# A change to a kernel

A Trainium2 kernel in raw Bass. Each change is traced through the code before it is run; then its result is given, and at the end why.

## The inputs

From the reference program:

~~~python
kernel_name = 'mk_prb_d1_jaxref_r4_0e6463'
~~~

The reference program's inputs, by name, type and shape:

~~~text
L0_attn_x: float32 [4, 2048, 256]
L0_attn_Wq: float32 [256, 256]
L0_attn_Wk: float32 [256, 256]
L0_attn_Wv: float32 [256, 256]
L0_attn_Wo: float32 [256, 256]
L0_ffn_w_gate: float32 [704, 256]
L0_ffn_w_up: float32 [704, 256]
L0_ffn_w_down: float32 [256, 704]
~~~

## The kernel

This version passes the check below. Parts that the changes do not touch are left out, as marked.

~~~python
from contextlib import ExitStack
import numpy as np
import concourse.bass as bass
from concourse import mybir
from concourse.bass import ds
ALU = mybir.AluOpType
ACT = mybir.ActivationFunctionType
F32 = mybir.dt.float32
I32 = mybir.dt.int32
BF16 = mybir.dt.bfloat16
AX = mybir.AxisListType
P = 128
BATCH, SEQ, DIM, HEADS, INNER = 4, 2048, 256, 16, 704
HEAD = DIM // HEADS
KT = DIM // P
GROUP = 512
GT = GROUP // P
TILES = BATCH * SEQ // P
GROUPS = BATCH * SEQ // GROUP
HG = 4
HGS = HEADS // HG
GU = 2 * INNER
IT = -(-INNER // P)
FP4_BLOCK = 16
FP4_DOWN = 1.0 - 2.0 ** -21
LN_EPS = 1e-5
MASK = -3.0e38
PARTS = 3
TERMS_Q = (0, 1, 2, 0, 1, 0)
TERMS_K = (0, 0, 0, 1, 1, 2)
TERMS = len(TERMS_Q)
ROWS = TERMS * HEAD
ROWS_M = ROWS + PARTS
VW = 2 * HEAD
QB = SEQ // GROUP
KB = SEQ // P
ITERS = HGS * BATCH
OUTW = HG * HEAD
OT = GT * OUTW
class Chain:
    def __init__(self, eng, sem):
        self.eng, self.sem, self.base, self.n = eng, sem, 0, 0
    def enter(self, base):
        self.base, self.n = base, 0
# ... lines 45 to 48 left out
def await_on(sp, passed, sem, value):
    sp.wait_ge(sem, value)
    sp.sem_inc(passed, 1)
def fp4(nc, link, src, out, amax, scale, inv, scaled, magic):
    shape = [src.shape[0], src.shape[1] // FP4_BLOCK, FP4_BLOCK]
    def blocks(ap):
        return ap.rearrange("p (n b) -> p n b", b=FP4_BLOCK)
    def spread(ap):
        return ap.unsqueeze(2).broadcast_to(shape)
    link(nc.vector.tensor_reduce(amax, blocks(src), AX.X, ALU.max, apply_absolute_value=True))
# ... lines 59 to 68 left out
def norm_ffn_qkv(nc, d, x_all, woT, identf):
    with ExitStack() as ctx:
        def sb(name, shape, dtype=F32):
            return ctx.enter_context(nc.sbuf_tensor(name, shape, dtype))
        def sem(name):
            return ctx.enter_context(nc.semaphore(name))
        gu = ctx.enter_context(nc.psum_tensor("gu", [P, 2, 3 * 512], F32))
        misc = ctx.enter_context(nc.psum_tensor("misc", [P, 2, 512], F32))
# ... lines 77 to 93 left out
        scale = sb("scale", [P, 64])
# ... lines 95 to 134 left out
        sp_passed = sem("sp_passed1")
# ... lines 136 to 141 left out
        BANK_JOBS = len(job_no) // 2
        assert len(job_no) % 2 == 0
        w_jobs = [("gu", k, r) for k in range(KT) for r in (0, 4, 8)] + [("down", i, 0) for i in (0, 2, 4, 5)]
        def wait_full(eng, g, job):
            n = job_no[job]
            eng.wait_ge(bank_full[n % 2], g * BANK_JOBS + n // 2 + 1)
# ... lines 148 to 151 left out
        def _(sp):
            sp.dma_start(wgu_raw, d["w_gu"].rearrange("(r p) k -> p r k", p=P)).then_inc(w_loaded, 16)
            sp.dma_start(wd_raw[:], d["w_down"].rearrange("(r p) k -> p r k", p=P)).then_inc(w_loaded, 16)
            sp.dma_start(identf[:], d["identf"]).then_inc(w_loaded, 16)
            sp.dma_start(wqkvT[:], d["wqkvT"].rearrange("(t p) n -> p t n", p=P)).then_inc(w_loaded, 16)
            sp.dma_start(woT[:], d["woT"].rearrange("(t p) n -> p t n", p=P)).then_inc(w_loaded, 16)
            xr = d["x"].rearrange("(t p) k -> p t k", p=P)
            for g in range(GROUPS):
                sp.dma_start(x_all[:, g * GT:(g + 1) * GT, :], xr[:, g * GT:(g + 1) * GT, :]).then_inc(x_loaded, 16)
            with sp.Fori(0, GROUPS) as g:
                await_on(sp, sp_passed, rope_ready, g + 1)
                sp.dma_start(cs[:, 0, :], d["cos"][:, ds(g * GROUP, GROUP)]).then_inc(cs_loaded, 16)
                sp.dma_start(cs[:, 1, :], d["sin"][:, ds(g * GROUP, GROUP)]).then_inc(cs_loaded, 16)
                for p, (ready, start) in enumerate(((part1_ready, 0), (part2_ready, 0), (part3_ready, 1))):
                    await_on(sp, sp_passed, ready, g + 1 + start)
                    for half in range(2):
                        for f in range(4):
                            dst = d["qkp"][p, f // 2, 2 * (f % 2) + half, ds(g, 1)].rearrange("a r c -> (a r) c")
                            sp.dma_start(dst, parts[64 * half:64 * half + 64, p, f, :]).then_inc(parts_stored, 16)
                for t in (GT - 2, GT - 1):
                    wait_taken(sp, g, ("v", t))
                    sp.sem_inc(sp_passed, 1)
                sp.dma_start(d["vscr"][:, ds(g, 1)].rearrange("h g p c -> p (h g) c"),
                             vt[:].rearrange("p h t a b -> p h (t a b)")).then_inc(v_stored, 16)
            await_on(sp, sp_passed, parts_stored, GROUPS * PARTS * 8 * 16 + 1)
            await_on(sp, sp_passed, v_stored, GROUPS * 16 + 1)
# ... lines 178 to 245 left out
        def _(act):
            for n, (kind, a, r0) in enumerate(w_jobs):
                act.wait_ge(w_turned, n + 1)
                if kind == "gu":
                    w = min(4, GU // P - r0) * P
                    nc.scalar.copy(wguT[:, a, r0 * P:r0 * P + w], misc[:, n % 2, 0:w]).then_inc(w_taken[n % 2], 1)
                elif a < 4:
                    nc.scalar.copy(wdT[:, a:a + 2, :], misc[:, n % 2, :].rearrange("p (a b) -> p a b", a=2)
                                   ).then_inc(w_taken[n % 2], 1)
                else:
                    w = min(P, INNER - a * P)
                    nc.scalar.copy(wdT[0:w, a, :], misc[0:w, n % 2, 0:DIM]).then_inc(w_taken[n % 2], 1)
            act.wait_ge(var_ready, 1)
            nc.scalar.activation(std[:], var[:], ACT.Sqrt).then_inc(std_ready, 1)
            def norm(g, t):
                nc.scalar.activation(xn[:, t, :], x_all[:, ds(g * GT + t, 1), :].rearrange("p a b -> p (a b)"),
                                     ACT.Identity, scale=rstd[:, ds(g * GT + t, 1)],
                                     bias=nmr[:, ds(g * GT + t, 1)]).then_inc(xn_ready, 1)
            act.wait_ge(ln_ready, 1)
            for t in range(GT):
                norm(0, t)
            def group(g, more):
                for kind, t in kinds:
                    if kind == "down":
                        continue
                    if kind == "gu":
                        act.wait_ge(gu_full, g * GT + t + 1)
                        nc.scalar.activation(silu[:, t % 2, :], gu[:, t % 2, 0:INNER], ACT.Silu).then_inc(silu_ready, 1)
                        if t == 1 and more:
                            wait_full(act, g, ("x", GT - 1))
                            for u in range(GT):
                                norm(g + 1, u)
                        continue
                    n = job_no[kind, t]
                    bank = misc[:, n % 2, :]
                    wait_full(act, g, (kind, t))
                    if kind == "x":
                        dst, src = xT[:, :, t * P:(t + 1) * P], bank.rearrange("p (k c) -> p k c", c=P)
                    elif kind == "qk":
                        if t == 0:
                            act.wait_ge(rest_ready, g + 1)
                        dst, src = raw[:, t, :], bank
                    elif kind == "v":
                        if t == 0:
                            act.wait_ge(v_stored, g * 16 + 1)
                        dst = vt[:, :, t, :, 0:HEAD]
                        src = bank[:, 0:DIM].rearrange("p (g h e) -> p g h e", g=HGS, h=HG)
                    elif kind == "h0":
                        dst, src = hT[:, t % 2, 0:4, :], bank.rearrange("p (k c) -> p k c", c=P)
                    else:
                        dst = hT[:, t % 2, 4:IT, :]
                        src = bank[:, 0:(IT - 4) * P].rearrange("p (k c) -> p k c", c=P)
                    nc.scalar.copy(dst, src).then_inc(bank_free[n % 2], 1)
            with act.Fori(0, GROUPS - 1) as g:
                group(g, True)
            group(GROUPS - 1, False)
        @block.gpsimd
        def _(pool):
            nc.gpsimd.memset(vt[:], 1.0).then_inc(pads_set, 1)
            for s, n in ((bank_free[0], 1), (bank_free[1], 1), (gu_free, 2), (rope_ready, 1), (rest_ready, 1),
                         (part3_ready, 1), (parts_stored, 1), (v_stored, 1)):
                pool.sem_inc(s, n)
            wide = [P, 4, GROUP]
            with pool.Fori(0, GROUPS) as g:
                pool.wait_ge(turn_ready, g + 1)
                pool.wait_ge(cs_loaded, g * 32 + 32)
                nc.gpsimd.tensor_tensor(raw[:], raw[:], cs[:, 0, :].unsqueeze(1).broadcast_to(wide),
                                        ALU.mult).then_inc(pool_chain, 1)
                nc.gpsimd.tensor_tensor(turned[:], turned[:], cs[:, 1, :].unsqueeze(1).broadcast_to(wide),
                                        ALU.mult).then_inc(pool_chain, 1)
                pool.wait_ge(pool_chain, g * 2 + 2)
                nc.gpsimd.tensor_tensor(raw[:], raw[:], turned[:], ALU.add).then_inc(rope_ready, 1)
                pool.wait_ge(part1_ready, g + 1)
                nc.gpsimd.tensor_tensor(turned[:], raw[:], parts[:, 0, :, :], ALU.subtract).then_inc(rest_ready, 1)
                pool.wait_ge(part2_ready, g + 1)
                nc.gpsimd.tensor_tensor(parts[:, 2, :, :], turned[:], parts[:, 1, :, :],
                                        ALU.subtract).then_inc(part3_ready, 1)
        @block.vector
        def _(dve):
# ... lines 325 to 371 left out
            def add_down(g, t):
                n = job_no["down", t]
                wait_full(dve, g, ("down", t))
                xt = x_all[:, ds(g * GT + t, 1), :].rearrange("p a b -> p (a b)")
                nc.vector.tensor_tensor(xt, misc[:, n % 2, 0:DIM], xt, ALU.add).then_inc(bank_free[n % 2], 1)
            quantise_x(0)
            first = link.n
            per_group = FP4_LINKS * (GT + 1)
            def group(g, more):
                link.enter(g * per_group + first)
                wait_taken(dve, g, ("qk", 2))
# ... lines 383 to 385 left out
                nc.vector.stream_shuffle(turned[:].rearrange("p a b -> p (a b)"), raw[:].rearrange("p a b -> p (a b)"),
                                         [i ^ (HEAD // 2) for i in range(32)]).then_inc(turn_ready, 1)
                hidden(g, 0)
                hidden(g, 1)
# ... lines 390 to 406 left out
def attention_plan():
    tiles, n = [], 0
    for qb in range(QB):
        for j in range(GT):
            for c in range(qb):
                for h in range(HG):
                    tiles.append(("tile", n, qb, j, c, h, 1, GROUP))
                    n += 1
            heads = (4, 2, 1, 1)[j]
            for h in range(0, HG, heads):
                tiles.append(("tile", n, qb, j, qb, h, heads, (j + 1) * P))
                n += 1
        tiles.append(("top", qb))
    events, rows, since = [], [], 0
    for t in tiles:
        events.append(t)
        if t[0] == "top":
            rows += [("row", t[1], j) for j in range(GT)]
            since = 0
        else:
            since += 1
            if rows and since >= 3:
                events.append(rows.pop(0))
    steps = [(qb, kb, kb - 4 * qb if kb >= 4 * qb else None) for qb in range(QB) for kb in range(4 * qb + 4)]
    weight = [GT if j is None else GT - j for _, _, j in steps]
    total, wait = sum(weight), sum(weight[:4])
    plan, done, at, out = [], 0, 0, []
    for n, (qb, kb, j) in enumerate(steps):
        plan.append(("scores", n, qb, kb, j))
        if n:
            plan.append(("weigh", n - 1, *steps[n - 1]))
        plan += out
        out = [("out", qb - 1)] if kb == 0 and n else []
        done += weight[n]
        upto = len(events) * max(0, done - wait) // (total - wait)
        plan += events[at:upto]
        at = upto
    plan += [("weigh", n, *steps[n])] + rows + [("out", QB - 1)]
    return plan, len(steps), sum(t[0] == "tile" for t in tiles)
def attention(nc, d, identf):
    plan, STEPS, MAX_TILES = attention_plan()
    assert MAX_TILES % 2 == 0
    PAIRS = 2 * STEPS
    ROW_JOBS = QB * GT
    last_step = {e[2]: e[1] for e in plan if e[0] == "scores"}
    first_tile = {}
    for e in plan:
        if e[0] == "tile":
            first_tile.setdefault(e[2], e[1])
    last_tile = {e[2]: e[1] for e in plan if e[0] == "tile"}
    with ExitStack() as ctx:
        def sb(name, shape, dtype=F32):
            return ctx.enter_context(nc.sbuf_tensor(name, shape, dtype))
        def sem(name):
            return ctx.enter_context(nc.semaphore(name))
        score = ctx.enter_context(nc.psum_tensor("score", [P, 4, GROUP], F32))
        acc = ctx.enter_context(nc.psum_tensor("acc", [P, GROUP], F32))
        tile = ctx.enter_context(nc.psum_tensor("tile", [P, 2, GROUP], F32))
        side = ctx.enter_context(nc.psum_tensor("side", [P, GROUP], F32))
        qs = [sb(f"qs{i}", [P, HG, SEQ], BF16) for i in range(2)]
        ks = [sb(f"ks{i}", [P, HG, SEQ], BF16) for i in range(2)]
        vs = [sb(f"vs{i}", [P, QB, GT, HG, VW]) for i in range(2)]
        prob = sb("prob", [P, 4, 2, GROUP])
        top = sb("top", [P, GT, HG, QB])
        topm = sb("topm", [P, GT * HG])
        rest = sb("rest", [P, GT * HG])
        top_parts = sb("top_parts", [P, QB, GT * HG, PARTS], BF16)
        acc_sb = sb("acc_sb", [P, GROUP])
        recip = sb("recip", [P, GT * HG])
        ot = sb("ot", [P, 2, GT * HG, HEAD])
        identb = sb("identb", [P, P], BF16)
        masks_f = sb("masks_f", [P, 2, P])
        masks = sb("masks_b", [P, 2, P], BF16)
        masks_loaded = sem("masks_loaded")
        consts_ready = sem("consts_ready")
        q_loaded = [[sem(f"q_loaded{i}_{c}") for c in range(QB)] for i in range(2)]
        k_loaded = [[sem(f"k_loaded{i}_{c}") for c in range(QB)] for i in range(2)]
        v_loaded = [sem("v_loaded0"), sem("v_loaded1")]
        scores_ready = sem("scores_ready")
        probs_ready = sem("probs_ready")
        pv_done = sem("pv_done")
        acc_taken = sem("acc_taken")
        tile_full = sem("tile_full")
        tile_taken = sem("tile_taken")
        dve_links = sem("dve_links")
        top_ready = sem("top_ready")
        row_full = sem("row_full")
        row_taken = sem("row_taken")
        out_full = sem("out_full")
        out_ready = sem("out_ready")
        out_stored = [sem("out_stored0"), sem("out_stored1")]
        sp_passed = sem("sp_passed2")
        block = ctx.enter_context(nc.Block())
        @block.sync
        def _(sp):
            sp.dma_start(masks_f[:], d["masks"].rearrange("m p c -> p m c")).then_inc(masks_loaded, 16)
            def stack(buf, which, terms, it, c, loaded):
                for n, part in enumerate(terms):
                    src = d["qkp"][part, which].rearrange("h g r c -> (h g) r c")[ds(it * QB + c, 1)]
                    sp.dma_start(buf[n * HEAD:(n + 1) * HEAD, :, c * GROUP:(c + 1) * GROUP],
                                 src.rearrange("a (h e) c -> e (a h) c", e=HEAD)).then_inc(loaded, 16)
            def v_load(par, it):
                src = d["vscr"].rearrange("h g p c -> (h g) p c")[ds(it * QB, QB)]
                sp.dma_start(vs[par][:].rearrange("p g t h e -> p g (t h e)"),
                             src.rearrange("g p c -> p g c")).then_inc(v_loaded[par], 16)
            for it in range(2):
                for c in range(QB):
                    stack(qs[it], 0, TERMS_Q, it, c, q_loaded[it][c])
                    stack(ks[it], 1, TERMS_K, it, c, k_loaded[it][c])
                v_load(it, it)
            def store(it, qb):
                await_on(sp, sp_passed, out_ready, it * QB + qb + 1)
                dst = d["oscr"].rearrange("h g p c -> (h g) p c")[ds(it * QB + qb, 1)]
                sp.dma_start(dst.rearrange("a p c -> (a p) c"),
                             ot[:, qb % 2].rearrange("p t e -> p (t e)")).then_inc(out_stored[qb % 2], 16)
            def iteration(it, par, more):
                for qb in range(QB):
                    if more:
                        await_on(sp, sp_passed, scores_ready, it * PAIRS + 2 * last_step[qb] + 2)
                        stack(qs[par], 0, TERMS_Q, it + 2, qb, q_loaded[par][qb])
                    if qb:
                        store(it, qb - 1)
                if more:
                    for c in range(QB):
                        stack(ks[par], 1, TERMS_K, it + 2, c, k_loaded[par][c])
                    await_on(sp, sp_passed, pv_done, it * STEPS + STEPS + 2)
                    v_load(par, it + 2)
                store(it, QB - 1)
            with sp.Fori(0, ITERS // 2 - 1) as i:
                iteration(i * 2, 0, True)
                iteration(i * 2 + 1, 1, True)
            iteration(ITERS - 2, 0, False)
            iteration(ITERS - 1, 1, False)
            await_on(sp, sp_passed, out_stored[0], ITERS * QB // 2 * 16 + 1)
            await_on(sp, sp_passed, out_stored[1], ITERS * QB // 2 * 16 + 1)
        @block.tensor
        def _(pe):
            pe.wait_ge(consts_ready, 4)
            def max_tile(it, i, par, e):
                _, n, qb, j, c, h0, heads, width = e
                if first_tile[qb] == n:
                    pe.wait_ge(q_loaded[par][qb], i * (TERMS * 16) + TERMS * 16)
                    pe.wait_ge(k_loaded[par][qb], i * (TERMS * 16) + TERMS * 16)
                pe.wait_ge(tile_taken, it * MAX_TILES + n + 1)
                q0, k0 = (GT * qb + j) * P, c * GROUP
                for h in range(heads):
                    mm = nc.tensor.matmul(tile[:, n % 2, h * width:(h + 1) * width],
                                          qs[par][0:ROWS, h0 + h, q0:q0 + P], ks[par][0:ROWS, h0 + h, k0:k0 + width],
                                          start=(h == 0), stop=True, skip_group_check=True)
                if c == qb:
                    for h in range(heads):
                        mm = nc.tensor.matmul(tile[:, n % 2, (h + 1) * width - P:(h + 1) * width], identb[:],
                                              masks[:, 0, :], start=False, stop=True, skip_group_check=True)
                mm.then_inc(tile_full, 1)
            def side_free(it, before):
                if before[0] == "row":
                    pe.wait_ge(row_taken, (it + 1) * ROW_JOBS + GT * before[1] + before[2] + 1)
                else:
                    pe.wait_ge(acc_taken, it * QB + before[1] + 2)
                    pe.wait_ge(out_ready, it * QB + before[1] + 1)
            def max_row(it, qb, j):
                pe.wait_ge(top_ready, it * QB + qb + 1)
                for h in range(HG):
                    mm = nc.tensor.matmul(side[ROWS:ROWS_M, h * P:(h + 1) * P], top_parts[:, qb, j * HG + h, :],
                                          identb[:], start=True, stop=True)
                mm.then_inc(row_full, 1)
            def scores(it, par, e):
                _, n, qb, kb, j = e
                if kb == 0:
                    pe.wait_ge(row_taken, it * ROW_JOBS + GT * (qb + 1))
                off = 0 if j is None else j * P
                width = GROUP - off
                for pair in range(2):
                    k = 2 * n + pair
                    pe.wait_ge(probs_ready, it * PAIRS + k + 1)
                    for u in range(2):
                        h = 2 * pair + u
                        bank = score[:, 2 * (k % 2) + u, :]
                        mm = nc.tensor.matmul(bank[:, 0:width], ks[par][0:ROWS_M, h, kb * P:(kb + 1) * P],
                                              qs[par][0:ROWS_M, h, qb * GROUP + off:(qb + 1) * GROUP],
                                              start=True, stop=True)
                        if j is not None:
                            mm = nc.tensor.matmul(bank[:, 0:P], identb[:], masks[:, 1, :], start=False, stop=True,
                                                  skip_group_check=True)
                    mm.then_inc(scores_ready, 1)
            def weigh(it, i, par, e):
                _, n, qb, kb, j = e
                if n == 0:
                    pe.wait_ge(v_loaded[par], i * 16 + 16)
                if kb == 0:
                    pe.wait_ge(acc_taken, it * QB + qb + 1)
                pe.wait_ge(probs_ready, it * PAIRS + 2 * n + 2 + 2)
                off = 0 if j is None else j * P
                for h in range(HG):
                    mm = nc.tensor.matmul(acc[h * VW:(h + 1) * VW, off:GROUP], vs[par][:, kb // GT, kb % GT, h, :],
                                          prob[:, (2 * n + h // 2) % 4, h % 2, 0:GROUP - off],
                                          start=(kb == 0), stop=True, skip_group_check=True)
                mm.then_inc(pv_done, 1)
            def out_turn(it, qb):
                pe.wait_ge(acc_taken, it * QB + qb + 2)
                for t in range(GT):
                    mm = nc.tensor.transpose(side[:, t * P:(t + 1) * P], acc_sb[:, t * P:(t + 1) * P], identf[:])
                mm.then_inc(out_full, 1)
            before = None
            for e in plan:
# ... lines 612 to 616 left out
                    max_row(0, e[1], e[2])
                    before = e
            def iteration(it, i, par, more):
                before = ("row", -1, GT - 1)
                for e in plan:
                    if e[0] == "scores":
                        scores(it, par, e)
                    elif e[0] == "weigh":
                        weigh(it, i, par, e)
                    elif e[0] == "out":
                        side_free(it, before)
                        out_turn(it, e[1])
                        before = e
                    elif more and e[0] == "tile":
                        max_tile(it + 1, i + par, 1 - par, e)
                    elif more and e[0] == "row":
                        side_free(it, before)
                        max_row(it + 1, e[1], e[2])
                        before = e
                pe.wait_ge(out_ready, it * QB + QB)
            with pe.Fori(0, ITERS // 2 - 1) as i:
                iteration(i * 2, i, 0, True)
                iteration(i * 2 + 1, i, 1, True)
            iteration(ITERS - 2, ITERS // 2 - 1, 0, True)
            iteration(ITERS - 1, ITERS // 2 - 1, 1, False)
        @block.scalar
        def _(act):
            def exponentials(it, e):
                _, n, qb, kb, j = e
                width = GROUP if j is None else GROUP - j * P
                act.wait_ge(pv_done, it * STEPS + n + 1)
                for pair in range(2):
                    k = 2 * n + pair
                    act.wait_ge(scores_ready, it * PAIRS + k + 1)
                    nc.scalar.activation(prob[:, k % 4, :, 0:width], score[:, 2 * (k % 2):2 * (k % 2) + 2, 0:width],
                                         ACT.Exp, scale=HEAD ** -0.5).then_inc(probs_ready, 1)
            def take_acc(it, e):
                act.wait_ge(pv_done, it * STEPS + e[1] + 1 + 2)
                nc.scalar.copy(acc_sb[:], acc[:]).then_inc(acc_taken, 1)
            def take_row(it, par, qb, j):
                act.wait_ge(row_full, it * ROW_JOBS + GT * qb + j + 1)
                q0 = (GT * qb + j) * P
                nc.scalar.copy(qs[par][ROWS:ROWS_M, :, q0:q0 + P],
                               side[ROWS:ROWS_M, :].rearrange("p (h q) -> p h q", h=HG)).then_inc(row_taken, 1)
            for e in plan:
                if e[0] == "row":
                    take_row(0, 0, e[1], e[2])
            def iteration(it, par, more):
                for e in plan:
                    if e[0] == "scores":
                        exponentials(it, e)
                    elif e[0] == "weigh" and e[1] == last_step[e[2]]:
                        take_acc(it, e)
                    elif more and e[0] == "row":
                        take_row(it + 1, 1 - par, e[1], e[2])
            with act.Fori(0, ITERS // 2 - 1) as i:
                iteration(i * 2, 0, True)
                iteration(i * 2 + 1, 1, True)
            iteration(ITERS - 2, 0, True)
            iteration(ITERS - 1, 1, False)
        @block.gpsimd
        def _(pool):
            for s, n in ((probs_ready, 2), (pv_done, 2), (acc_taken, 1), (tile_taken, 2), (out_stored[0], 1),
                         (out_stored[1], 1)):
                pool.sem_inc(s, n)
            for par in range(2):
                nc.gpsimd.memset(ks[par][ROWS:P, :, :], 1.0).then_inc(consts_ready, 1)
        @block.vector
        def _(dve):
            link = Chain(dve, dve_links)
            TOP_LINKS, OUT_LINKS = 4 * QB, QB
            nc.vector.tensor_copy(identb[:], identf[:]).then_inc(consts_ready, 1)
            dve.wait_ge(masks_loaded, 16)
            nc.vector.tensor_copy(masks[:], masks_f[:]).then_inc(consts_ready, 1)
            def reduce_tile(it, e):
                _, n, qb, j, c, h0, heads, width = e
                dve.wait_ge(tile_full, it * MAX_TILES + n + 1)
                nc.vector.tensor_reduce(top[:, j, h0:h0 + heads, c],
                                        tile[:, n % 2, 0:heads * width].rearrange("p (h k) -> p h k", h=heads),
                                        AX.X, ALU.max).then_inc(tile_taken, 1)
            def maxima(it, qb):
                dve.wait_ge(tile_taken, it * MAX_TILES + last_tile[qb] + 1 + 2)
                part = top_parts[:, qb]
                link(nc.vector.tensor_reduce(topm[:], top[:, :, :, 0:qb + 1].rearrange("p j h c -> p (j h) c"),
                                             AX.X, ALU.max, negate=True))
                link(nc.vector.tensor_copy(part[:, :, 0], topm[:]))
                link(nc.vector.tensor_tensor(rest[:], topm[:], part[:, :, 0], ALU.subtract))
                link(nc.vector.tensor_copy(part[:, :, 1], rest[:]))
                nc.vector.tensor_tensor(part[:, :, 2], rest[:], part[:, :, 1], ALU.subtract).then_inc(top_ready, 1)
            def normalise(it, qb):
                dve.wait_ge(out_full, it * QB + qb + 1)
                sums = side[:].rearrange("p (t e) -> p t e", e=VW)
                link(nc.vector.reciprocal(recip[:], sums[:, :, HEAD]))
                dve.wait_ge(out_stored[qb % 2], it * (QB // 2 * 16) + qb // 2 * 16 + 1)
                nc.vector.tensor_tensor(ot[:, qb % 2], sums[:, :, 0:HEAD],
                                        recip[:].unsqueeze(2).broadcast_to([P, GT * HG, HEAD]),
                                        ALU.mult).then_inc(out_ready, 1)
            for e in plan:
                if e[0] == "tile":
                    reduce_tile(0, e)
                elif e[0] == "top":
                    maxima(0, e[1])
            def iteration(it, more):
                link.enter(it * (TOP_LINKS + OUT_LINKS) + TOP_LINKS)
                for e in plan:
                    if e[0] == "out":
                        normalise(it, e[1])
                    elif more and e[0] == "tile":
                        reduce_tile(it + 1, e)
                    elif more and e[0] == "top":
                        maxima(it + 1, e[1])
                assert link.n == OUT_LINKS + TOP_LINKS * more
            with dve.Fori(0, ITERS // 2 - 1) as i:
                iteration(i * 2, True)
                iteration(i * 2 + 1, True)
            iteration(ITERS - 2, True)
            iteration(ITERS - 1, False)
def out_projection(nc, d, x_all, woT, identf, out):
    PAIR = 2 * GT
    with ExitStack() as ctx:
        def sb(name, shape, dtype=F32):
            return ctx.enter_context(nc.sbuf_tensor(name, shape, dtype))
        def sem(name):
            return ctx.enter_context(nc.semaphore(name))
        turned = ctx.enter_context(nc.psum_tensor("o_turned", [P, 2, 512], F32))
        prod = ctx.enter_context(nc.psum_tensor("o_prod", [P, 2, 512], F32))
# ... lines 743 to 751 left out
        sp_passed = sem("sp_passed3")
        block = ctx.enter_context(nc.Block())
        @block.sync
        def _(sp):
            rows = out.rearrange("(g t p) k -> g p t k", t=GT, p=P)
            def load(g, par):
                for h in range(HGS):
                    src = d["oscr"][h, ds(g, 1)].rearrange("a p (t e) -> p (a t) e", e=OUTW)
                    sp.dma_start(att[par][:, :, h * OUTW:(h + 1) * OUTW], src).then_inc(att_loaded[par], 16)
            load(0, 0)
            load(1, 1)
            def pair(i, more):
                for par in range(2):
                    if more:
                        await_on(sp, sp_passed, turn_full, i * PAIR + GT * (par + 1) + 2)
                        load(i * 2 + 2 + par, par)
                    await_on(sp, sp_passed, prod_taken, i * PAIR + GT * (par + 1) + 2)
                    sp.dma_start(rows[ds(i * 2 + par, 1)].rearrange("a p t k -> p (a t) k"), y[par][:]
                                 ).then_inc(y_stored[par], 16)
            with sp.Fori(0, GROUPS // 2 - 1) as i:
                pair(i, True)
            pair(GROUPS // 2 - 1, False)
            await_on(sp, sp_passed, y_stored[0], GROUPS // 2 * 16 + 1)
            await_on(sp, sp_passed, y_stored[1], GROUPS // 2 * 16 + 1)
        @block.tensor
        def _(pe):
            def turn(i, t):
                par = t // GT
                if t % GT == 0:
                    pe.wait_ge(att_loaded[par], i * (16 * HGS) + 16 * HGS)
                pe.wait_ge(turn_taken, i * PAIR + t + 1)
                for k in range(KT):
                    mm = nc.tensor.transpose(turned[:, t % 2, k * P:(k + 1) * P],
                                             att[par][:, t % GT, k * P:(k + 1) * P], identf[:])
                mm.then_inc(turn_full, 1)
            def project(i, t):
                pe.wait_ge(turn_taken, i * PAIR + t + 1 + 2)
                pe.wait_ge(prod_taken, i * PAIR + t + 1)
                for k in range(KT):
                    mm = nc.tensor.matmul(prod[:, t % 2, 0:DIM], attT[:, t % 2, k * P:(k + 1) * P], woT[:, k, :],
                                          start=(k == 0), stop=(k == KT - 1))
                mm.then_inc(prod_full, 1)
            with pe.Fori(0, GROUPS // 2) as i:
                for t in range(PAIR):
                    turn(i, t)
                    if t:
                        project(i, t - 1)
                project(i, PAIR - 1)
        @block.scalar
        def _(act):
            with act.Fori(0, GROUPS // 2) as i:
                for t in range(PAIR):
                    act.wait_ge(turn_full, i * PAIR + t + 1 + 2)
                    act.wait_ge(prod_full, i * PAIR + t + 1)
                    nc.scalar.copy(attT[:, t % 2, :], turned[:, t % 2, 0:DIM]).then_inc(turn_taken, 1)
        @block.gpsimd
        def _(pool):
            for s, n in ((turn_full, 2), (turn_taken, 2), (prod_full, 2), (prod_taken, 2), (y_stored[0], 1),
                         (y_stored[1], 1)):
                pool.sem_inc(s, n)
        @block.vector
        def _(dve):
            with dve.Fori(0, GROUPS // 2) as i:
                for t in range(PAIR):
                    par = t // GT
                    if t % GT == 0:
                        dve.wait_ge(y_stored[par], i * 16 + 1)
                    dve.wait_ge(prod_full, i * PAIR + t + 1 + 2)
                    nc.vector.tensor_tensor(y[par][:, t % GT, :], prod[:, t % 2, 0:DIM],
                                            x_all[:, ds(i * PAIR + t, 1), :].rearrange("p a b -> p (a b)"),
                                            ALU.add).then_inc(prod_taken, 1)
def program(nc, d, out):
    d["qkp"] = nc.dram_tensor("qkp", [PARTS, 2, HGS, GROUPS, OUTW, GROUP], BF16).ap()
    d["vscr"] = nc.dram_tensor("vscr", [HGS, GROUPS, P, GT * HG * VW], F32).ap()
    d["oscr"] = nc.dram_tensor("oscr", [HGS, GROUPS, P, OT], F32).ap()
    with nc.sbuf_tensor("x_all", [P, TILES, DIM], F32) as x_all, nc.sbuf_tensor("woT_sb", [P, KT, DIM], F32) as woT, \
            nc.sbuf_tensor("identf_sb", [P, P], F32) as identf:
# ... lines 829 to 831 left out
def constants():
# ... lines 833 to 836 left out
    cos = np.cos(angle).astype(np.float32).T[dim % half]
    sin = np.sin(angle).astype(np.float32).T[dim % half] * np.where(dim < half, -1, 1).astype(np.float32)[:, None]
    row, col = np.indices((P, P))
    masks = np.stack([np.where(col <= row, 0.0, MASK), np.where(col >= row, 0.0, MASK)]).astype(np.float32)
    return {"cos": np.tile(cos, (1, BATCH)), "sin": np.tile(sin, (1, BATCH)).astype(np.float32), "masks": masks,
            "identf": np.eye(P, dtype=np.float32)}
def kernel(L0_attn_x, L0_attn_Wq, L0_attn_Wk, L0_attn_Wv, L0_attn_Wo, L0_ffn_w_gate, L0_ffn_w_up, L0_ffn_w_down):
    from concourse import bacc
    from concourse.bass_utils import run_bass_kernel_spmd
    a = {
        "x": np.asarray(L0_attn_x).reshape(BATCH * SEQ, DIM),
        "wqkvT": np.concatenate([np.asarray(w).T for w in (L0_attn_Wq, L0_attn_Wk, L0_attn_Wv)], axis=1),
        "woT": np.asarray(L0_attn_Wo).T,
        "w_gu": np.concatenate([np.asarray(L0_ffn_w_gate), np.asarray(L0_ffn_w_up)], axis=0),
        "w_down": np.asarray(L0_ffn_w_down),
    }
    a.update(constants())
    a = {k: np.ascontiguousarray(v) for k, v in a.items()}
    nc = bacc.Bacc("TRN2", target_bir_lowering=False, num_devices=1)
    d = {k: nc.dram_tensor(f"in_{k}", v.shape, mybir.dt.from_np(v.dtype), kind="ExternalInput").ap()
         for k, v in a.items()}
    out = nc.dram_tensor("out", (BATCH * SEQ, DIM), F32, kind="ExternalOutput").ap()
    program(nc, d, out)
    r = run_bass_kernel_spmd(nc, [{f"in_{k}": v for k, v in a.items()}], core_ids=[0])
    return r.results[0]["out"].reshape(BATCH, SEQ, DIM)
~~~

## The check

Each version is built for the chip and then run in the instruction-level simulator with its race detector on. The run must end, and the outputs must be finite and agree with the reference within bounds. A version can fail by a data race, a semaphore race, a deadlock, NaN or inf, wrong values, a read of memory that it has not written, or a refusal by the build. The simulator fills memory that was never written with NaN and refuses most reads of bytes that still belong to an earlier tile.

## Change 1, to the kernel above

~~~diff
--- before.py
+++ after.py
@@ -420,35 +420,49 @@
     events, rows, since = [], [], 0
     for t in tiles:
         events.append(t)
+        since += 1
         if t[0] == "top":
             rows += [("row", t[1], j) for j in range(GT)]
             since = 0
-        else:
-            since += 1
-            if rows and since >= 3:
-                events.append(rows.pop(0))
+        elif rows and since >= 3:
+            events.append(rows.pop(0))
+    def cost(e):
+        return e[6] * e[7] + 64 if e[0] == "tile" else 0
     steps = [(qb, kb, kb - 4 * qb if kb >= 4 * qb else None) for qb in range(QB) for kb in range(4 * qb + 4)]
     weight = [GT if j is None else GT - j for _, _, j in steps]
-    total, wait = sum(weight), sum(weight[:4])
-    plan, done, at, out = [], 0, 0, []
+    total, done = sum(weight), 0
+    events_total = sum(cost(e) for e in events)
+    plan, at, spent, due = [], 0, 0, {}
     for n, (qb, kb, j) in enumerate(steps):
-        plan.append(("scores", n, qb, kb, j))
+        units = [[("scores", HG * n + h, n, qb, kb, j)] for h in range(HG)]
         if n:
-            plan.append(("weigh", n - 1, *steps[n - 1]))
-        plan += out
-        out = [("out", qb - 1)] if kb == 0 and n else []
+            units.append([("weigh", n - 1, *steps[n - 1])])
+        if kb == 0 and n:
+            due[n + 1] = ("out", qb - 1)
+        if n in due:
+            units[-1].append(due[n])
+        for u, unit in enumerate(units):
+            plan += unit
+            upto = events_total * (done + weight[n] * (u + 1) / len(units)) / total
+            while at < len(events) and spent + cost(events[at]) / 2 <= upto:
+                spent += cost(events[at])
+                plan.append(events[at])
+                at += 1
         done += weight[n]
-        upto = len(events) * max(0, done - wait) // (total - wait)
-        plan += events[at:upto]
-        at = upto
-    plan += [("weigh", n, *steps[n])] + rows + [("out", QB - 1)]
+    plan += [("weigh", n, *steps[n])] + events[at:] + rows + [("out", QB - 1)]
     return plan, len(steps), sum(t[0] == "tile" for t in tiles)
+def slot_free(it, n, per_iteration, slots):
+    if n >= slots:
+        return it * per_iteration + n + 1
+    last = max(m for m in range(per_iteration - slots, per_iteration) if m % slots == n)
+    return it * per_iteration + last - per_iteration + 1 + slots
 def attention(nc, d, identf):
     plan, STEPS, MAX_TILES = attention_plan()
     assert MAX_TILES % 2 == 0
-    PAIRS = 2 * STEPS
+    HEAD_STEPS = HG * STEPS
+    SCORE_SLOTS, TILE_SLOTS, PROB_SLOTS = 3, 3, 2 * HG
     ROW_JOBS = QB * GT
-    last_step = {e[2]: e[1] for e in plan if e[0] == "scores"}
+    last_step = {e[2]: e[1] for e in plan if e[0] == "weigh"}
     first_tile = {}
     for e in plan:
         if e[0] == "tile":
@@ -459,14 +473,14 @@
             return ctx.enter_context(nc.sbuf_tensor(name, shape, dtype))
         def sem(name):
             return ctx.enter_context(nc.semaphore(name))
-        score = ctx.enter_context(nc.psum_tensor("score", [P, 4, GROUP], F32))
+        score = ctx.enter_context(nc.psum_tensor("score", [P, SCORE_SLOTS, GROUP], F32))
         acc = ctx.enter_context(nc.psum_tensor("acc", [P, GROUP], F32))
-        tile = ctx.enter_context(nc.psum_tensor("tile", [P, 2, GROUP], F32))
+        tile = ctx.enter_context(nc.psum_tensor("tile", [P, TILE_SLOTS, GROUP], F32))
         side = ctx.enter_context(nc.psum_tensor("side", [P, GROUP], F32))
         qs = [sb(f"qs{i}", [P, HG, SEQ], BF16) for i in range(2)]
         ks = [sb(f"ks{i}", [P, HG, SEQ], BF16) for i in range(2)]
         vs = [sb(f"vs{i}", [P, QB, GT, HG, VW]) for i in range(2)]
-        prob = sb("prob", [P, 4, 2, GROUP])
+        prob = sb("prob", [P, PROB_SLOTS, GROUP])
         top = sb("top", [P, GT, HG, QB])
         topm = sb("topm", [P, GT * HG])
         rest = sb("rest", [P, GT * HG])
@@ -475,9 +489,9 @@
         recip = sb("recip", [P, GT * HG])
         ot = sb("ot", [P, 2, GT * HG, HEAD])
         identb = sb("identb", [P, P], BF16)
-        masks_f = sb("masks_f", [P, 2, P])
-        masks = sb("masks_b", [P, 2, P], BF16)
-        masks_loaded = sem("masks_loaded")
+        maskb = sb("maskb", [P, P], BF16)
+        mask = sb("mask", [P, GROUP])
+        mask_loaded = sem("mask_loaded")
         consts_ready = sem("consts_ready")
         q_loaded = [[sem(f"q_loaded{i}_{c}") for c in range(QB)] for i in range(2)]
         k_loaded = [[sem(f"k_loaded{i}_{c}") for c in range(QB)] for i in range(2)]
@@ -488,6 +502,7 @@
         acc_taken = sem("acc_taken")
         tile_full = sem("tile_full")
         tile_taken = sem("tile_taken")
+        dve_passed = sem("dve_passed")
         dve_links = sem("dve_links")
         top_ready = sem("top_ready")
         row_full = sem("row_full")
@@ -499,7 +514,7 @@
         block = ctx.enter_context(nc.Block())
         @block.sync
         def _(sp):
-            sp.dma_start(masks_f[:], d["masks"].rearrange("m p c -> p m c")).then_inc(masks_loaded, 16)
+            sp.dma_start(mask[:], d["mask"]).then_inc(mask_loaded, 16)
             def stack(buf, which, terms, it, c, loaded):
                 for n, part in enumerate(terms):
                     src = d["qkp"][part, which].rearrange("h g r c -> (h g) r c")[ds(it * QB + c, 1)]
@@ -515,20 +530,25 @@
                     stack(ks[it], 1, TERMS_K, it, c, k_loaded[it][c])
                 v_load(it, it)
             def store(it, qb):
-                await_on(sp, sp_passed, out_ready, it * QB + qb + 1)
+                await_on(sp, sp_passed, out_ready, it * QB + qb + 2)
                 dst = d["oscr"].rearrange("h g p c -> (h g) p c")[ds(it * QB + qb, 1)]
                 sp.dma_start(dst.rearrange("a p c -> (a p) c"),
                              ot[:, qb % 2].rearrange("p t e -> p (t e)")).then_inc(out_stored[qb % 2], 16)
             def iteration(it, par, more):
                 for qb in range(QB):
+                    if more and qb == QB - 1:
+                        for c in range(QB - 1):
+                            await_on(sp, sp_passed, scores_ready, it * HEAD_STEPS + HG * (last_step[qb - 1] + GT * (c + 1) + 1))
+                            stack(ks[par], 1, TERMS_K, it + 2, c, k_loaded[par][c])
+                            if c == 0:
+                                store(it, qb - 1)
                     if more:
-                        await_on(sp, sp_passed, scores_ready, it * PAIRS + 2 * last_step[qb] + 2)
+                        await_on(sp, sp_passed, scores_ready, it * HEAD_STEPS + HG * (last_step[qb] + 1))
                         stack(qs[par], 0, TERMS_Q, it + 2, qb, q_loaded[par][qb])
-                    if qb:
+                    if 0 < qb < QB - 1 or (qb and not more):
                         store(it, qb - 1)
                 if more:
-                    for c in range(QB):
-                        stack(ks[par], 1, TERMS_K, it + 2, c, k_loaded[par][c])
+                    stack(ks[par], 1, TERMS_K, it + 2, QB - 1, k_loaded[par][QB - 1])
                     await_on(sp, sp_passed, pv_done, it * STEPS + STEPS + 2)
                     v_load(par, it + 2)
                 store(it, QB - 1)
@@ -547,23 +567,19 @@
                 if first_tile[qb] == n:
                     pe.wait_ge(q_loaded[par][qb], i * (TERMS * 16) + TERMS * 16)
                     pe.wait_ge(k_loaded[par][qb], i * (TERMS * 16) + TERMS * 16)
-                pe.wait_ge(tile_taken, it * MAX_TILES + n + 1)
+                pe.wait_ge(tile_taken, slot_free(it, n, MAX_TILES, TILE_SLOTS))
                 q0, k0 = (GT * qb + j) * P, c * GROUP
                 for h in range(heads):
-                    mm = nc.tensor.matmul(tile[:, n % 2, h * width:(h + 1) * width],
+                    mm = nc.tensor.matmul(tile[:, n % TILE_SLOTS, h * width:(h + 1) * width],
                                           qs[par][0:ROWS, h0 + h, q0:q0 + P], ks[par][0:ROWS, h0 + h, k0:k0 + width],
                                           start=(h == 0), stop=True, skip_group_check=True)
-                if c == qb:
-                    for h in range(heads):
-                        mm = nc.tensor.matmul(tile[:, n % 2, (h + 1) * width - P:(h + 1) * width], identb[:],
-                                              masks[:, 0, :], start=False, stop=True, skip_group_check=True)
                 mm.then_inc(tile_full, 1)
             def side_free(it, before):
                 if before[0] == "row":
                     pe.wait_ge(row_taken, (it + 1) * ROW_JOBS + GT * before[1] + before[2] + 1)
                 else:
                     pe.wait_ge(acc_taken, it * QB + before[1] + 2)
-                    pe.wait_ge(out_ready, it * QB + before[1] + 1)
+                    pe.wait_ge(out_ready, it * QB + before[1] + 2)
             def max_row(it, qb, j):
                 pe.wait_ge(top_ready, it * QB + qb + 1)
                 for h in range(HG):
@@ -571,35 +587,32 @@
                                           identb[:], start=True, stop=True)
                 mm.then_inc(row_full, 1)
             def scores(it, par, e):
-                _, n, qb, kb, j = e
-                if kb == 0:
+                _, k, n, qb, kb, j = e
+                h = k % HG
+                if kb == 0 and h == 0:
                     pe.wait_ge(row_taken, it * ROW_JOBS + GT * (qb + 1))
                 off = 0 if j is None else j * P
                 width = GROUP - off
-                for pair in range(2):
-                    k = 2 * n + pair
-                    pe.wait_ge(probs_ready, it * PAIRS + k + 1)
-                    for u in range(2):
-                        h = 2 * pair + u
-                        bank = score[:, 2 * (k % 2) + u, :]
-                        mm = nc.tensor.matmul(bank[:, 0:width], ks[par][0:ROWS_M, h, kb * P:(kb + 1) * P],
-                                              qs[par][0:ROWS_M, h, qb * GROUP + off:(qb + 1) * GROUP],
-                                              start=True, stop=True)
-                        if j is not None:
-                            mm = nc.tensor.matmul(bank[:, 0:P], identb[:], masks[:, 1, :], start=False, stop=True,
-                                                  skip_group_check=True)
-                    mm.then_inc(scores_ready, 1)
+                pe.wait_ge(probs_ready, slot_free(it, k, HEAD_STEPS, SCORE_SLOTS))
+                bank = score[:, k % SCORE_SLOTS, :]
+                mm = nc.tensor.matmul(bank[:, 0:width], ks[par][0:ROWS_M, h, kb * P:(kb + 1) * P],
+                                      qs[par][0:ROWS_M, h, qb * GROUP + off:(qb + 1) * GROUP],
+                                      start=True, stop=True)
+                if j is not None:
+                    mm = nc.tensor.matmul(bank[:, 0:P], maskb[:], identb[:], start=False, stop=True,
+                                          skip_group_check=True)
+                mm.then_inc(scores_ready, 1)
             def weigh(it, i, par, e):
                 _, n, qb, kb, j = e
                 if n == 0:
                     pe.wait_ge(v_loaded[par], i * 16 + 16)
                 if kb == 0:
                     pe.wait_ge(acc_taken, it * QB + qb + 1)
-                pe.wait_ge(probs_ready, it * PAIRS + 2 * n + 2 + 2)
+                pe.wait_ge(probs_ready, it * HEAD_STEPS + HG * (n + 1) + SCORE_SLOTS)
                 off = 0 if j is None else j * P
                 for h in range(HG):
                     mm = nc.tensor.matmul(acc[h * VW:(h + 1) * VW, off:GROUP], vs[par][:, kb // GT, kb % GT, h, :],
-                                          prob[:, (2 * n + h // 2) % 4, h % 2, 0:GROUP - off],
+                                          prob[:, (HG * n + h) % PROB_SLOTS, 0:GROUP - off],
                                           start=(kb == 0), stop=True, skip_group_check=True)
                 mm.then_inc(pv_done, 1)
             def out_turn(it, qb):
@@ -617,7 +630,8 @@
                     max_row(0, e[1], e[2])
                     before = e
             def iteration(it, i, par, more):
-                before = ("row", -1, GT - 1)
+                pe.wait_ge(row_taken, (it + 1) * ROW_JOBS)
+                before = ("out", -1)
                 for e in plan:
                     if e[0] == "scores":
                         scores(it, par, e)
@@ -633,7 +647,6 @@
                         side_free(it, before)
                         max_row(it + 1, e[1], e[2])
                         before = e
-                pe.wait_ge(out_ready, it * QB + QB)
             with pe.Fori(0, ITERS // 2 - 1) as i:
                 iteration(i * 2, i, 0, True)
                 iteration(i * 2 + 1, i, 1, True)
@@ -642,14 +655,13 @@
         @block.scalar
         def _(act):
             def exponentials(it, e):
-                _, n, qb, kb, j = e
+                _, k, n, qb, kb, j = e
                 width = GROUP if j is None else GROUP - j * P
-                act.wait_ge(pv_done, it * STEPS + n + 1)
-                for pair in range(2):
-                    k = 2 * n + pair
-                    act.wait_ge(scores_ready, it * PAIRS + k + 1)
-                    nc.scalar.activation(prob[:, k % 4, :, 0:width], score[:, 2 * (k % 2):2 * (k % 2) + 2, 0:width],
-                                         ACT.Exp, scale=HEAD ** -0.5).then_inc(probs_ready, 1)
+                if k % HG == 0:
+                    act.wait_ge(pv_done, it * STEPS + n + 1)
+                act.wait_ge(scores_ready, it * HEAD_STEPS + k + 1)
+                nc.scalar.activation(prob[:, k % PROB_SLOTS, 0:width], score[:, k % SCORE_SLOTS, 0:width],
+                                     ACT.Exp, scale=HEAD ** -0.5).then_inc(probs_ready, 1)
             def take_acc(it, e):
                 act.wait_ge(pv_done, it * STEPS + e[1] + 1 + 2)
                 nc.scalar.copy(acc_sb[:], acc[:]).then_inc(acc_taken, 1)
@@ -676,8 +688,8 @@
             iteration(ITERS - 1, 1, False)
         @block.gpsimd
         def _(pool):
-            for s, n in ((probs_ready, 2), (pv_done, 2), (acc_taken, 1), (tile_taken, 2), (out_stored[0], 1),
-                         (out_stored[1], 1)):
+            for s, n in ((probs_ready, SCORE_SLOTS), (pv_done, 2), (acc_taken, 1), (tile_taken, TILE_SLOTS),
+                         (out_ready, 1), (out_stored[0], 1), (out_stored[1], 1)):
                 pool.sem_inc(s, n)
             for par in range(2):
                 nc.gpsimd.memset(ks[par][ROWS:P, :, :], 1.0).then_inc(consts_ready, 1)
@@ -686,16 +698,24 @@
             link = Chain(dve, dve_links)
             TOP_LINKS, OUT_LINKS = 4 * QB, QB
             nc.vector.tensor_copy(identb[:], identf[:]).then_inc(consts_ready, 1)
-            dve.wait_ge(masks_loaded, 16)
-            nc.vector.tensor_copy(masks[:], masks_f[:]).then_inc(consts_ready, 1)
+            dve.wait_ge(mask_loaded, 16)
+            nc.vector.tensor_copy(maskb[:], mask[:, GROUP - P:GROUP]).then_inc(consts_ready, 1)
             def reduce_tile(it, e):
                 _, n, qb, j, c, h0, heads, width = e
                 dve.wait_ge(tile_full, it * MAX_TILES + n + 1)
-                nc.vector.tensor_reduce(top[:, j, h0:h0 + heads, c],
-                                        tile[:, n % 2, 0:heads * width].rearrange("p (h k) -> p h k", h=heads),
-                                        AX.X, ALU.max).then_inc(tile_taken, 1)
+                bank = tile[:, n % TILE_SLOTS, :]
+                if c < qb:
+                    nc.vector.tensor_reduce(top[:, j, h0, c:c + 1], bank, AX.X, ALU.max).then_inc(tile_taken, 1)
+                    return
+                dve.sem_inc(dve_passed, 1)
+                for h in range(heads):
+                    head = bank[:, h * width:(h + 1) * width]
+                    last = nc.vector.tensor_tensor_reduce(
+                        out=head, in0=head, in1=mask[:, GROUP - width:GROUP],
+                        scale=1.0, scalar=MASK, op0=ALU.add, op1=ALU.max, accum_out=top[:, j, h0 + h, c:c + 1])
+                last.then_inc(tile_taken, 1)
             def maxima(it, qb):
-                dve.wait_ge(tile_taken, it * MAX_TILES + last_tile[qb] + 1 + 2)
+                dve.wait_ge(tile_taken, it * MAX_TILES + last_tile[qb] + 1 + TILE_SLOTS)
                 part = top_parts[:, qb]
                 link(nc.vector.tensor_reduce(topm[:], top[:, :, :, 0:qb + 1].rearrange("p j h c -> p (j h) c"),
                                              AX.X, ALU.max, negate=True))
@@ -837,8 +857,8 @@
     cos = np.cos(angle).astype(np.float32).T[dim % half]
     sin = np.sin(angle).astype(np.float32).T[dim % half] * np.where(dim < half, -1, 1).astype(np.float32)[:, None]
     row, col = np.indices((P, P))
-    masks = np.stack([np.where(col <= row, 0.0, MASK), np.where(col >= row, 0.0, MASK)]).astype(np.float32)
-    return {"cos": np.tile(cos, (1, BATCH)), "sin": np.tile(sin, (1, BATCH)).astype(np.float32), "masks": masks,
+    mask = np.concatenate([np.zeros((P, GROUP - P)), np.where(col <= row, 0.0, MASK)], axis=1).astype(np.float32)
+    return {"cos": np.tile(cos, (1, BATCH)), "sin": np.tile(sin, (1, BATCH)).astype(np.float32), "mask": mask,
             "identf": np.eye(P, dtype=np.float32)}
 def kernel(L0_attn_x, L0_attn_Wq, L0_attn_Wk, L0_attn_Wv, L0_attn_Wo, L0_ffn_w_gate, L0_ffn_w_up, L0_ffn_w_down):
     from concourse import bacc
~~~

### Trace

**Step 1. Hunks in order.**
- `attention_plan`: scores become one event per head, `("scores", k, n, qb, kb, j)`. Max-tile events are spread by `cost`, and "out" goes through `due`.
- `slot_free` is added. `PAIRS` becomes `HEAD_STEPS`, there are slot counts 3, 3 and 8, and `last_step` is read from "weigh".
- PSUM `score` goes from 4 to 3 banks and `tile` from 2 to 3. `prob` is reshaped to 8 slots. `mask`, `maskb` and `dve_passed` are new.
- SP: k chunks reload earlier, and the store waits on `out_ready` use +2.
- PE: the mask matmuls of max tiles are removed, scores are per head, and the end-of-iteration `out_ready` wait is removed.
- ACT: one exponential per head.
- Pool: initial increments 3 and 3, and `out_ready` gets 1.
- DVE: `tensor_tensor_reduce` writes in place on diagonal tiles.
- Constants: one `[P, 512]` mask.

**Step 2. Constants.** STEPS = 4+8+12+16 = 40 and HEAD_STEPS = 160. Tiles per qb are 16·qb + (1+2+4+4), so 11+27+43+59 = 140, which is even. ITERS = 16. `last_step` takes `e[2]` = qb and `e[1]` = n from "weigh" tuples: 3, 11, 23, 39. The final weigh is appended after the loop, so 39 is present. `since` counts as before, because a top still resets it to 0. Events not placed by the float comparison are caught by `events[at:]`. PSUM is 3+1+3+1 = 8 banks, exactly full. SBUF grows by about 0.75 KiB, far from any limit by the printed shapes.

**Step 3. Does a score slot get overwritten before its exponential?** `probs_ready` starts at 3. For k=3 the wait is 4, which means exponential 0 is done, and slot 0 is the one reused. For k=80 the wait is 81, meaning exponential 77, and 80−77 = 3. At iteration 1, k=0, the candidates are 157, 158, 159; 159%3 = 0, so the wait is 160+159−160+1+3 = 163, which is 3+160. For k=1, last is 157 and the wait is 161; for k=2, last is 158 and the wait is 162. All are exact. At it=0 the first wait is 3, which only the pool's single increment can supply, since no exponential can precede the first score.

**Step 4. Tile slots.** The last three are 137 (slot 2), 138 (slot 0) and 139 (slot 1). At n=0 the wait is it·140+2, and tile 138 of the previous iteration finishes at 3+139 = 142 = 140+2. n=1 gives +3 and n=2 gives +1. In iteration 0 the first wait, ≥2, again falls to the pool alone. `maxima` waits last+1+3, matching the new seed. Each tile owns a whole bank, so a PE write and a DVE access meet on different banks.

**Step 5. `prob` and `pv_done`.** 160%8 = 0, so slots line up across iterations. Exponential 4n waits `pv_done` ≥ it·40+n+1, and with seed 2 that is weigh n−2, the last reader of those four slots. Heads 1 to 3 follow on the same queue. `weigh` waits it·160+4(n+1)+3, so all four heads have been written. This holds.

**Step 6. In-place DVE reduction.** `out=head, in0=head` are fp32 PSUM and `in1=mask[...]` is SBUF. Only one tensor input is from PSUM and the write is 4-byte, which the Trainium skill's PSUM page permits. `accum_out` is `[P,1]` in `top`. Widths are 128·4, 256·2, 384 and 512, each at most one bank. The mask slice `GROUP-width:GROUP` puts the triangle over the last 128 columns, where the old matmul put it. Score + (−3e38) stays finite, and the max seed −3e38 loses to the valid diagonal. `tensor_tensor_reduce` is not used elsewhere in the printed lines, so its exact builder signature cannot be checked here.
Only the last head increments `tile_taken`. Is an earlier head's write complete then? The VectorE page says the next op does not start until the pipe empties, and the queue is strict FIFO, so completions follow order. The read of `top` is separately guarded by `maxima`'s wait on `tile_taken`. `dve.sem_inc(dve_passed, 1)` just absorbs the wait, and nobody waits on that semaphore.

**Step 7. has_written bits on tiles.** `start=(h == 0)` clears the bank and later heads write disjoint columns with clear bits. DVE writes leave the bits alone, and the next tile starts with a clear again. No stale accumulation arises.

**Step 8. Score mask.** `maskb.T @ identb` gives the transpose of "col <= row is 0", so zero where col ≥ row, equal to the old `masks[1]`. The bf16 value of −3e38 is finite. `consts_ready` still reaches 4: two memsets and two copies, with the `maskb` copy behind `mask_loaded`.

**Step 9. `side` without the removed wait.** `before = ("out", -1)` makes the first use wait `out_ready` ≥ it·4+1. With seed 1 that means all of the previous iteration's four normalisations. For "out" qb the wait is it·4+qb+2. Could a normalisation stand in for the pool's 1? The first `side` use of iteration 0 waits ≥1 before any transposition that could enable a normalisation, so the pool's increment comes first causally. Row uses wait on `row_taken`, and `pe.wait_ge(row_taken, (it + 1) * ROW_JOBS)` asks for 16 rows at it=0 (from the prologue) and 256 at it=15, the exact total. The prologue's remaining lines are left out.

**Step 10. Early k reload.** qb=3 covers steps 24 to 39. For c=0 the wait is 4·(23+4+1) = 112, which covers steps up to 27, kb 0 to 3. For c=2 it is 144, up to step 35. Chunk 3 follows the wait for 160. Do max tiles still read `ks[par]`? Those of `it` ran in iteration it−1, and those running now use `1 - par`. Rows 96 and up are untouched. q chunks wait 4·(last_step+1), which is right.

**Step 11. Stores and deadlock.** With `more`, store 0 falls at qb=1, store 1 at qb=2, store 2 inside c==0 and store 3 at the end, once each. normalise(2) comes at step 25 and needs store 0, issued after step 11. normalise(it+1, 0) needs store(it, 2), available after step 27. "out" is due at steps 5, 13 and 25, one step after the last weigh of its block, so `take_acc` precedes it in the plan. `acc_sb` is rewritten only after `pv_done` of a later last step (11, 23, 39, then 3 of the next iteration), which PE raises after those transposes. All engines walk one plan and every wait points to an earlier event, while SP never waits on a later iteration. No cycle appears.

**Step 12. `top_parts`, `top`, `qs` rows.** `maxima(it+1, qb)` rewrites parts after `tile_full` of tiles PE issued behind the older `max_row` reads, and PE completes in order. `take_row` writes `qs[1-par]` after `row_full`, behind the older scores. The `Chain` call body is left out, but its use is unchanged and the link counts per iteration are the same.

**Step 13. Weighing.** No fault was found. The riskiest new access is the in-place `tensor_tensor_reduce` on a PSUM bank that PE reuses, closed by `slot_free` on `tile_taken` with `last.then_inc(tile_taken, 1)`. What remains is the builder's or the detector's treatment of that new instruction. The forecast is a pass.

Verdict before the run: it passes the check (chance of passing: 82 in 100).

### Result

The version passed the check.

## Why change 1 passed

A near version failed with a data race:

~~~text
RaceCondition: Single-core race (core 0)
WRITE(unused) without proper synchronization with prior op WRITE(unused) which is DVE instruction #1191, but this WRITE is only synchronized with DVE instructions through #1190.
Prior Instruction I-10292 : DVE TENSOR_TENSOR_REDUCE_ADD_MAX out=[dt.float32@unused_set:[[512, 128], [1, 128]], dt.float32@top_set:[[64, 128], [1, 1]]] in=[dt.float32@tile_set:[[1536, 128], [1, 128]], dt.float32@mask_set+384:[[512, 128], [1, 128]], -300000000000000000000000000000000000000, 1] isa_opcode=174 verify=True op_name=TENSOR_TENSOR_REDUCE_ADD_MAX rd1_en=True subdim=0 shape=CustomDveShape.TTSS imm2=0.0 row=1 perf_max=0 stateful=False 
[cut]
~~~

From that version to this one (the hunks that bear on the fault; 8 others are left out):

~~~diff
--- before.py
+++ after.py
@@ -491,6 +490,6 @@
         ot = sb("ot", [P, 2, GT * HG, HEAD])
         identb = sb("identb", [P, P], BF16)
+        maskb = sb("maskb", [P, P], BF16)
         mask = sb("mask", [P, GROUP])
-        unused = sb("unused", [P, GROUP])
         mask_loaded = sem("mask_loaded")
         consts_ready = sem("consts_ready")
@@ -718,6 +710,7 @@
                 dve.sem_inc(dve_passed, 1)
                 for h in range(heads):
+                    head = bank[:, h * width:(h + 1) * width]
                     last = nc.vector.tensor_tensor_reduce(
-                        out=unused[:, 0:width], in0=bank[:, h * width:(h + 1) * width], in1=mask[:, GROUP - width:GROUP],
+                        out=head, in0=head, in1=mask[:, GROUP - width:GROUP],
                         scale=1.0, scalar=MASK, op0=ALU.add, op1=ALU.max, accum_out=top[:, j, h0 + h, c:c + 1])
                 last.then_inc(tile_taken, 1)
~~~

The easiest place to break was the elementwise output of the diagonal reductions, which nothing needs: only `accum_out` is used. The near version sent it to one shared scratch, `out=unused[:, 0:width]`, for every head, slot and tile. The Vector queue issues these back to back, with no wait between heads.

The rule comes from the message: one `unused` write follows another, and the later is "only synchronized with DVE instructions through #1190" while the prior is #1191. So the checker does not count program order on one engine as synchronization for that pair. The prior instruction has width 128 and no printed offset into `tile_set` or `top_set`, so it is head 0 of a four-head tile in slot 0. The second is cut off, likely head 1.

Here `head = bank[:, h * width:(h + 1) * width]` with `out=head, in0=head` gives each head its own columns of the tile's bank, so heads of one tile share no output. Between uses of a bank, PE waits on `tile_taken` through `slot_free`, and DVE waits on `tile_full`, so reuse has a semaphore chain. The `accum_out` columns differ by `h0 + h`.

No printed line reads `unused`, so the overlap had no value to spoil. The added `maskb` line belongs to the score mask and does not bear on this message; the 8 other hunks are not printed.

On a chip. No chip run of this version is shown, and a pass in the simulator leaves that open.

The trace in hindsight. Step 6 decided it, with steps 4 and 7, but partly by a wrong reason. Step 6 is false in "the next op does not start until the pipe empties": the VectorE page adds that the DRAIN is no data-visibility fence and that a next op that is not held starts earlier. The message, too, does not let program order cover two writes of one place, so this argument would have cleared the near version. What closes the overlap between heads is disjoint columns per head; step 7 names them, but only for the matmuls. Disjoint columns do not answer the question step 6 asked, whether the last head's increment of `tile_taken` covers the earlier heads: the pass shows only that this checker accepts it, and the read of `top` is not separately guarded, since `maxima` waits on that same increment. The recounted slot, wait and step numbers hold. The pass settles the build and checker doubt about `tensor_tensor_reduce` that steps 6 and 13 left open. Steps 9 and 12 leaned on left-out prologue and `Chain` lines.

To carry over. To carry over, when an unneeded elementwise output goes with an accumulated result, check that instructions on the Vector queue write different bytes or have a wait or an explicit drain between them; this checker does not take queue order as enough for two writes.
